# A change to a kernel

A Trainium2 kernel in raw Bass. Each change is traced through the code before it is run; then its result is given, and at the end why.

## The inputs

From the reference program:

~~~python
kernel_name = 'mk_adaln_ffn_d2_seqx_r8_e472f6'
~~~

The reference program's inputs, by name, type and shape:

~~~text
x: float32 [32, 128, 128]
cond_1024: float32 [32, 128]
L0_cond_gate_w: float32 [384, 4]
L0_cond_gate_b: float32 [4]
L0_cond_time_w: float32 [128, 8]
L0_cond_time_b: float32 [8]
L0_cond_ew1: float32 [4, 128, 512]
L0_cond_eb1: float32 [4, 512]
L0_cond_ew2: float32 [4, 512, 128]
L0_cond_eb2: float32 [4, 128]
L0_cond_sw1: float32 [128, 512]
L0_cond_sb1: float32 [512]
L0_cond_sw2: float32 [512, 128]
L0_cond_sb2: float32 [128]
L0_ffn_w_router: float32 [128, 8]
L0_ffn_w_gating: float32 [128, 8]
L0_ffn_w_gate: float32 [8, 128, 512]
L0_ffn_w_up: float32 [8, 128, 512]
L0_ffn_w_down: float32 [8, 512, 128]
L1_cond_W_router: float32 [8, 256]
L1_cond_router_bias: float32 [8]
L1_cond_s_w1: float32 [2, 256, 128]
L1_cond_s_w3: float32 [2, 256, 128]
L1_cond_s_w2: float32 [2, 128, 256]
L1_cond_r_w1: float32 [8, 128, 128]
L1_cond_r_w2: float32 [8, 128, 128]
L1_ffn_U1: float32 [128, 32]
L1_ffn_V1: float32 [32, 512]
L1_ffn_b1: float32 [512]
L1_ffn_U2: float32 [512, 32]
L1_ffn_V2: float32 [32, 128]
L1_ffn_b2: float32 [128]
~~~

## The kernel

This version passes the check below. Parts that the changes do not touch are left out, as marked.

~~~python
from contextlib import ExitStack
import concourse.bass as bass
from concourse import mybir
ALU = mybir.AluOpType
ACT = mybir.ActivationFunctionType
F32 = mybir.dt.float32
F32R = mybir.dt.float32r
AX = mybir.AxisListType.X
P = 128
NB = 32
NT = NB * P
BLK = 512
NBLK = NT // BLK
SEG = (0, 42, 86, 128)
LATE = NBLK - 3
LAG = 5
NH = LAG + 1
NS = 6
NG = 3
NZ = 4
NO = 2
WARM = 2
SM = {}
# ... lines 24 to 30 left out
SMALL = _at
SOON = SM["m2"][1]
AW = 1024
BW = 1536
UP = 2048
DN = 1536
FW = 1184
BIG = 3e38
FULL, SMALL_GROUPS, WIDE = 12, 8, 2
NGRP = FULL + SMALL_GROUPS
NPAIR = 4 * NGRP
def group_order():
    rows = [(4 * i, 4 if i < FULL else 2 if i < NGRP - WIDE else 3, i) for i in range(NGRP)]
    of = {"F": rows[:FULL], "H": rows[FULL:NGRP - WIDE], "T": rows[NGRP - WIDE:]}
    return [of[c].pop(0) for c in "HFFFHFTFFHFTFFHFFHFH"]
def group_slots():
    slots = [4 * i + j + 1 for i in range(FULL) for j in range(4)]
    for i in range(SMALL_GROUPS):
        a = 4 * FULL + 2 * i + 1
        slots += [a, a + 1, a + 4 if i >= SMALL_GROUPS - WIDE else -1, -1]
    return slots
GROUPS = group_order()
FRONT = 6
UROW = 1024 + 4
DROW = 1024 + 1 + P
NR = 3
LOW = slice(64, 96)
class Item:
    def __init__(self, kind, blk, ex, f, last):
        self.kind, self.blk, self.ex, self.f, self.last = kind, blk, ex, f, last
        self.cols = GROUPS[blk][1] * P if kind == "G" else BLK
        self.whole = kind == "F" and (f % 2 == 1 and (blk, f) != (NBLK - 1, 3) if blk >= LATE else (blk, f) in ((0, 1), (2, 1)))
        self.inplace = kind in "AG"
        self.border = ex if kind == "R" and blk % 2 == 1 and blk < NBLK - 1 else 0
        self.later = self.border == 6 or (kind, blk, ex) == ("R", NBLK - 1, 5)
class Order:
    def __init__(self, sem):
        self.sem, self.at = sem, {}
    def add(self, key):
        self.at[key] = len(self.at) + 1
    def of(self, key):
        return self.sem, self.at[key]
# ... lines 73 to 83 left out
    def shared(blk):
        return [Item("S", blk, f // 2, f % 2, False) for f in range(4)]
    def routed(blk):
        return [Item("R", blk, e, 0, e == 7) for e in range(8)]
    def final(blk):
        return [Item("F", blk, 0, f, f == 3) for f in range(4)]
# ... lines 90 to 98 left out
def bc(ap, axis, shape):
    return ap.unsqueeze(axis).to_broadcast(shape)
def build(nc, x_d, small_d, pack_d, wa_d, wb_d, wc_d, wf_d, scr_d, wup_d, wdown_d, out_d):
    with ExitStack() as ctx:
        def sb(name, shape, dt=F32, c=None):
            return (c or ctx).enter_context(nc.sbuf_tensor(name, shape, dt))
        def sem(name):
            return ctx.enter_context(nc.semaphore(name))
        XT = sb("XT", [P, NBLK, BLK])
        XHL = sb("XHL", [P, NBLK, 2, BLK], F32R)
        XH, XL = XHL[:, :, 0, :], XHL[:, :, 1, :]
        XSAMPLE = XT[:, :, :].rearrange("p b n -> p (b n)").rearrange("p (s t) -> p s t", t=P)
# ... lines 111 to 113 left out
        ST = sb("ST", [P, 2, BW])
        CWB = sb("CWB", [P, 2, 4 * BLK])
        HH = sb("HH", [P, NH, BLK], F32R)
        HL = sb("HL", [P, NH, BLK], F32R)
        TMP = sb("TMP", [P, 2, BLK])
        CB = sb("CB", [P, 2, BLK])
        LR = sb("LR", [P, NB, 16])
        TP = sb("TP", [P, NB, 8])
        Gs = sb("Gs", [P, 3, NB])
        Wseg = sb("Wseg", [P, 3, 4])
        WR = sb("WR", [P, 2, 8], F32R)
        RZ = sb("RZ", [P, 2, 224], F32R)
# ... lines 126 to 128 left out
        WP = sb("WP", [P, NPAIR])
# ... lines 130 to 140 left out
        GX = sb("GX", [P, NR, BLK], F32, actx)
        GHL = sb("GHL", [P, 2, 2, BLK], F32R, actx)
        AC = sb("AC", [P, NB + 4, P], F32, actx)
        WAS = sb("WAS", [P, 2, 2, 512], F32R, actx)
        GWU = sb("GWU", [P, NR, UROW], F32R, actx)
        GWD = sb("GWD", [P, NR, DROW], F32R, actx)
        WM = sb("WM", [P, 2, BLK], F32, actx)
        actx.close()
        Hf = sb("Hf", [P, NS, BLK])
        FOLD = sb("FOLD", [P, 12, 32])
        WBH1 = sb("WBH1", [P, BW], F32R)
        WBL1 = sb("WBL1", [P, BW], F32R)
        WCH = sb("WCH", [P, UP], F32R)
        WCL = sb("WCL", [P, UP], F32R)
        V2S = sb("V2S", [P, P], F32R)
        V1S = sb("V1S", [P, BLK], F32R)
        Sg = sb("Sg", [P, NG, BLK])
        WD = sb("WD", [P, 12, 4, 32], F32R)
        U2S = sb("U2S", [P, 4, 4, 32], F32R)
        U2F = sb("U2F", [P, BLK])
        PH = sb("PH", [P, BLK], F32R)
        PS = sb("PS", [P, 2, BLK], F32R)
        QS = sb("QS", [P, BLK], F32R)
        ps = [ctx.enter_context(nc.psum_tensor(f"ps{i}", [P, BLK], F32)) for i in range(8)]
        WBH, WBL = [WBH0, WBH1], [WBL0, WBL1]
        zb, ob, ab = ps[0:NZ], ps[NZ:NZ + NO], ps[NZ + NO:8]
        def S(name):
            return sm[:, SM[name][0]:SM[name][1]]
        def col(name, i=0):
            a = SM[name][0] + i
            return sm[:, a:a + 1]
        f_x = [sem(f"f_x{i}") for i in range(NBLK)]
        f_sm, f_sm2, f_pack = sem("f_sm"), sem("f_sm2"), sem("f_pack")
        f_st = [sem("f_st0"), sem("f_st1")]
        f_wa = [sem(f"f_wa{i}") for i in range(5)]
        f_tile, f_tile2 = sem("f_tile"), sem("f_tile2")
        s_tile_hi, s_tile_lo = sem("s_tile_hi"), sem("s_tile_lo")
        f_scr = [[sem(f"f_scr{i}{g}") for g in range(2)] for i in range(2)]
        f_cw = [sem("f_cw0"), sem("f_cw1")]
        f_first = [sem(f"f_first{i}") for i in range(NBLK)]
        f_wex = [sem(f"f_wex{i}") for i in range(4)]
        f_gx, f_gu, f_gd = [[sem(f"{n}{i}") for i in range(NR)] for n in ("f_gx", "f_gu", "f_gd")]
        f_gate = [[sem(f"f_gate{p}{i}") for i in range(8)] for p in range(2)]
        f_u2 = sem("f_u2")
        f_out = [sem(f"f_out{i}") for i in range(NBLK)]
        s_zero = sem("s_zero")
        s_warm = sem("s_warm")
        s_z = sem("s_z")
        s_down = sem("s_down")
        s_small = sem("s_small")
        s_act = sem("s_act")
        s_prod = sem("s_prod")
        s_gated = sem("s_gated")
        s_hi_act, s_hi_dve = sem("s_hi_act"), sem("s_hi_dve")
# ... lines 195 to 203 left out
        s_ab, s_ph, s_ps = sem("s_ab"), sem("s_ph"), sem("s_ps")
# ... lines 205 to 220 left out
        pos = {(it.kind, it.blk, it.ex, it.f): it for it in real}
# ... lines 222 to 226 left out
        def done(kind, blk, ex, f):
            return pos[kind, blk, ex, f].d
# ... lines 229 to 233 left out
        def when(times, after=0):
            return {t + after: b for b, t in enumerate(times)}
# ... lines 236 to 264 left out
        read_q, last_mm, add_y = when(t_f, 1), when(t_f, 5), when(t_f, 6)
# ... lines 266 to 331 left out
        def hidden(it):
            if it.kind in "AGF":
                return s_act, it.n + 1
            return (s_gated, n_gated[it.n]) if it.kind == "R" else (s_prod, n_prod[it.n])
        def hidden_place(it):
            return zb[it.z[0] % NZ][:, 0:it.cols] if it.inplace else Hf[:, it.n % NS, :]
        def z_free(z):
            it, j = z_users[z]
            if it.kind == "R":
                return s_gated, n_gated[it.n]
            if it.inplace:
                return lo[it.n]
            return (s_act, it.n + 1) if j == 0 else (s_prod, n_prod[it.n])
        def sg_free(it):
            n = it.n - NG
            while n >= 0:
                if real[n].kind in "BS":
                    return hidden(real[n])
                n -= NG
            return None
# ... lines 352 to 360 left out
        def o_free(u):
            return (s_fin, u + 1) if u < n_units_ab else (s_ps, u - n_units_ab + 1)
# ... lines 363 to 366 left out
        def acc_done(t):
            return s_acc, sum(GROUPS[g][1] for g in range(min(t + 1, NGRP))) + max(0, t + 1 - NGRP)
        def acc_a(b):
            return acc_done(NGRP - 1) if b < FRONT else (s_fin, pos["A", b, 0, 3].u + 1)
        ab_of, ab_done = {}, Order(s_ab)
        small = Order(s_small)
        ph = Order(s_ph)
        w_hi, w_lo = Order(s_w_hi), Order(s_w_lo)
        scr_slots = {}
        for k in range(slots):
# ... lines 377 to 421 left out
                small.add((four[k], "four"))
            if k in four_turn:
                ab_of[four_turn[k], "logits", 1] = len(ab_of)
                small.add((four_turn[k], "logits"))
            if k in four_logit:
                ab_done.add((four_logit[k], 7))
            if k in low_rank:
                ph.add(("P", low_rank[k]))
            if k in read_q:
                ph.add(("Q", read_q[k]))
                ab_done.add(("Q", read_q[k]))
            if k in last_mm:
                ab_of["y", last_mm[k]] = len(ab_of)
                small.add(("y", last_mm[k]))
            if k in add_y:
                ab_done.add(("y", add_y[k]))
            if LAG <= k < len(items) + LAG and items[k - LAG] and items[k - LAG].kind == "F":
                if items[k - LAG].new and items[k - LAG].blk < NBLK - 1:
                    ab_of["Q", items[k - LAG].blk] = len(ab_of)
            if k in split_wb:
                w_hi.add(("B",) + split_wb[k])
                w_lo.add(("B",) + split_wb[k])
            if k in split_wc:
                w_hi.add(("C",) + split_wc[k])
                w_lo.add(("C",) + split_wc[k])
# ... lines 447 to 450 left out
        ab_user = {i: key for key, i in ab_of.items()}
        def ab_bank(key):
            return ab[ab_of[key] % 2]
        def ab_free(key):
            user = ab_user[ab_of[key] - 2]
            if user == "gl":
                user = "t"
            if user[0] == "pick":
                return s_q4, 3 + user[1]
            if user[1:2] == ("four",):
                return s_four, 1 if user[0] == "A" else 2
            if user[1:2] == ("logits",):
                user = user[0], 7
            if user[:2] == ("A", "half"):
                user = "A", 4 * user[2] + 3
            return ab_done.of(user)
        def out_place(b):
            return CB[:, b % 2, :] if b < NBLK - 2 else Sg[:, b % 2, :]
        def q_bank(b):
            if b == NBLK - 1:
                return ob[(pos["R", b, 7, 0].u + 1) % NO]
            return ab_bank(("Q", b))
        def pick_place(g):
            v = lambda a: a.rearrange("p (t e) -> p t e", e=8)
            return [v(ab_bank(("pick", g))[:, i * 128:i * 128 + 128]) for i in range(3)]
        def ph_free(key):
            before = [k for k, v in ph.at.items() if v == ph.at[key] - 1]
            if not before:
                return None
            return (s_ps, before[0][1] + 1) if before[0][0] == "P" else ab_done.of(before[0])
# ... lines 481 to 486 left out
        st_count = {key: i + 1 for fills in st_fills for i, key in enumerate(fills)}
        for key in st_fills[1]:
            st_count[key] += 1
        def st_split(key):
            if key[0] == "B":
                return w_lo.of(("B", key[1], 2))
            return [w_lo.of(("C", 0, 512)), w_lo.of(("C", 1, 512)), small.of("fold"), w_hi.of("v2")][key[1]]
# ... lines 494 to 504 left out
        def gate_place(b, ex):
            if b % 2:
                return ST[:, ex // 3, ex % 3 * BLK:ex % 3 * BLK + BLK] if ex < 6 else TMP[:, ex - 6, :]
            return CWB[:, ex // 4, (ex % 4) * BLK:(ex % 4) * BLK + BLK]
        stage_a = [ST[:, 0, 0:AW], ST[:, 1, 0:AW], CWB[:, 0, 0:AW], CWB[:, 0, AW:2 * AW], CWB[:, 1, 0:AW]]
        def tokens(it, part):
            return GHL[:, it.blk % 2, part, 0:it.cols] if it.kind == "G" else XHL[:, it.blk, part, :]
        def tokens_loaded(g):
            return f_gx[g % NR], 16 * sum(GROUPS[i][1] for i in range(g % NR, g + 1, NR))
        def up_weights(it, j):
            if it.kind in "AG":
                a = it.f * P
                wh, wl = expert_weights(0 if it.kind == "A" else it.blk % NR + 1, 0)
                return wh[:, a:a + P], wl[:, a:a + P]
            if it.kind == "B":
                a = j * 512 + it.f * P
                return WBH[it.ex % 2][:, a:a + P], WBL[it.ex % 2][:, a:a + P]
            a = it.ex * 512 + j * 256 + it.f * P if it.kind == "S" else 1024 + it.ex * P
            return WCH[:, a:a + P], WCL[:, a:a + P]
        def down_weights(it):
            if it.kind in "AG":
                a = it.f * P
                wh, wl = expert_weights(0 if it.kind == "A" else it.blk % NR + 1, 1)
                return wh[:, a:a + P], wl[:, a:a + P]
            a = 1024 + it.f * P
            return WBH[it.ex % 2][:, a:a + P], WBL[it.ex % 2][:, a:a + P]
        def expert_weights(i, h):
            if i == 0:
                return WAS[:, h, 0, :], WAS[:, h, 1, :]
            w = (GWD if h else GWU)[:, (i - 1) % NR, :]
            return w[:, 0:512], w[:, 512:1024]
        def biases(g):
            return GWU[:, g % NR, 1024:UROW].bitcast(F32)
        def result_bias(g):
            return GWD[:, g % NR, 1024:1025].bitcast(F32)
        def result_mask(g):
            return GWD[:, g % NR, 1025:DROW].bitcast(F32)
        def block_sums(b):
            return AC[:, 4 * b:4 * b + 4, :].rearrange("p s t -> p (s t)")
        def low_weights(it):
            i = 2 * it.ex + it.f if it.kind == "S" else 4 + it.ex
            return (WD[:, i, :, :] if it.kind in "SR" else U2S[:, it.f, :, :]).rearrange("p r c -> p (r c)")
        def sync_program(e):
            e.dma_start(XT[:, 0, :], x_d[:, 0:BLK]).then_inc(f_x[0], 16)
            e.dma_start(stage_a[0][:, 512:AW], wa_d[:, 512:AW]).then_inc(f_wa[1], 16)
            e.dma_start(sm[:, 0:SOON], small_d[:, 0:SOON]).then_inc(f_sm, 16)
            for b in range(1, NBLK):
                e.dma_start(XT[:, b, :], x_d[:, b * BLK:(b + 1) * BLK]).then_inc(f_x[b], 16)
            e.dma_start(stage_a[1], wa_d[:, AW:2 * AW]).then_inc(f_st[1], 16)
            for i in range(2, 5):
                e.dma_start(stage_a[i], wa_d[:, i * AW:(i + 1) * AW]).then_inc(f_wa[i], 16)
# ... lines 556 to 558 left out
            for k in range(slots):
                for b, ex in gate_slots.get(k, []):
                    if b > 1:
                        e.wait_ge(s_gated, n_gated[pos["R", b - 2, ex, 0].n])
                    elif b and ex < 6:
                        e.wait_ge(*st_split(st_fills[ex // 3][-1]))
# ... lines 565 to 572 left out
                if k in turned_a:
                    g = turned_a[k]
                    e.wait_ge(*ab_done.of(("A", "turn", g)))
                    e.dma_start(scr_d[0, g], q3[:, 0:P]).then_inc(f_scr[0][g], 16)
                    e.wait_ge(f_scr[0][g], 16)
# ... lines 578 to 621 left out
                if k in load_d:
                    g = load_d[k]
                    e.wait_ge(s_fin, pos["G", g - NR, 0, 3].u + 1)
                    load_down(e, g, found[g])
                if k in fill_b:
# ... lines 627 to 636 left out
                    else:
                        e.wait_ge(s_wa_lo, 1)
                        e.wait_ge(s_wa0_lo, 1)
                    e.dma_start(ST[:, slot, :], wb_d[ex]).then_inc(f_st[slot], 16)
                if k in turned_b:
                    g = turned_b[k]
                    e.wait_ge(*ab_done.of(("B", "turn", g)))
                    e.dma_start(scr_d[1, g], q3[:, 0:P]).then_inc(f_scr[1][g], 16)
                if k in fill_c:
# ... lines 646 to 649 left out
                    if i < 2:
                        e.dma_start(ST[:, slot, 0:1024], wc_d[:, i * 1024:i * 1024 + 1024]).then_inc(f_st[slot], 16)
                    elif i == 2:
                        e.dma_start(ST[:, slot, 0:DN], wc_d[:, UP:UP + DN]).then_inc(f_st[slot], 16)
                    else:
                        e.dma_start(ST[:, slot, 0:FW], wf_d).then_inc(f_st[slot], 16)
                if k == whole_u2:
                    e.wait_ge(s_down, last_a)
                    e.dma_start(U2F[:, :], wf_d[:, 544:1056]).then_inc(f_u2, 16)
                if k in add_y:
                    b = add_y[k]
                    e.wait_ge(*ab_done.of(("y", b)))
                    e.dma_start(out_d[:, b * BLK:b * BLK + BLK], out_place(b)).then_inc(f_out[b], 16)
                if LAG <= k < len(items) + LAG and items[k - LAG]:
                    it = items[k - LAG]
                    if it.kind == "B" and it.last and it.blk % 4 == 3 and it.ex < 7:
                        g = it.blk // 4
                        e.wait_ge(s_fin, it.u + 1)
                        src = scr_d[0, g].rearrange("(e t) k -> e (t k)", e=8)[it.ex + 1].partition_broadcast(P)
                        e.dma_start(CWB[:, g, :], src).then_inc(f_cw[g], 16)
            for b in range(NBLK):
                e.wait_ge(f_out[b], 16)
        def indices(engine, g, a, b, most):
            _, v = nc.values_load_multi_w_load_instructions(
                index[0:1, GROUPS[g][2], a:b], engines=(engine,), min_val=0, max_val=most,
                skip_runtime_bounds_check_because="the table counts 32 samples and 4 experts and is clamped")
            return v
        def sources(g):
            v = indices(mybir.EngineType.SP, g, 0, 5, NB - 1)
            expert = nc.s_assert_within(v[4], 0, 3, skip_runtime_bounds_check_because="the table counts 4 experts and is clamped")
            return v[0:GROUPS[g][1]] + (expert,)
        def load_tokens(e, g, v):
            for j in range(GROUPS[g][1]):
                e.dma_start(GX[:, g % NR, j * P:j * P + P],
                            XSAMPLE[:, bass.ds(v[j], 1), :].rearrange("p s t -> p (s t)")).then_inc(f_gx[g % NR], 16)
        def load_up(e, g, v):
            e.dma_start(GWU[:, g % NR, :].bitcast(F32),
                        wup_d[bass.ds(v[-1], 1)].rearrange("x p n -> (x p) n")).then_inc(f_gu[g % NR], 16)
        def load_down(e, g, v):
            e.dma_start(GWD[:, g % NR, :].bitcast(F32),
                        wdown_d[bass.ds(v[-1], 1)].rearrange("x p n -> (x p) n")).then_inc(f_gd[g % NR], 16)
        def tensor_program(e):
# ... lines 692 to 697 left out
            for k in range(slots):
                if k == g_gates:
# ... lines 700 to 703 left out
                    for x in range(4):
                        mm = e.matmul(bk[:, 264 + NPAIR:264 + 2 * NPAIR], S("ones")[0:NB, :], pairs[0:NB, 1, x, :],
                                      start=x == 0, stop=x == 3)
                    mm.then_inc(s_small, 1)
                if k == text + 2:
                    e.wait_ge(*ab_free("text"))
# ... lines 710 to 739 left out
                if k in four:
# ... lines 741 to 746 left out
                    for q in range(4):
                        w = RZ[:, 0 if layer == "A" else 1, 96 - 32 * q:224 - 32 * q]
                        e.matmul(bk[:, :], w, XH[:, 4 + q, :], start=q == 0, stop=False)
                        mm = e.matmul(bk[:, :], w, XL[:, 4 + q, :], start=False, stop=q == 3)
                    mm.then_inc(s_small, 1)
                if k in four_turn:
                    layer = four_turn[k]
# ... lines 754 to 756 left out
                    for t in range(4):
                        mm = e.transpose(bk[:, t * P:t * P + P], CB[:, 0, t * P:t * P + P], S("ident"))
                    mm.then_inc(s_small, 1)
                if k in turn_b:
                    g = turn_b[k]
                    e.wait_ge(*ab_free(("B", "turn", g)))
                    e.wait_ge(s_q4, 3 + g)
                    e.transpose(ab_bank(("B", "turn", g))[:, 0:P], q4[:, :], S("ident")).then_inc(s_small, 1)
                if k == fold:
                    bk = ab_bank("fold")
                    e.wait_ge(*ab_free("fold"))
                    e.wait_ge(f_st[0], 16 * st_count["C", 2])
                    e.wait_ge(f_st[1], 16 * st_count["C", 3])
                    for i in range(12):
                        mm = e.matmul(bk[:, i * 32:i * 32 + 32], ST[:, 0, i * P:i * P + P], ST[:, 1, 0:32],
                                      start=True, stop=True)
                    mm.then_inc(s_small, 1)
                if k in last_mm:
                    b = last_mm[k]
                    bk = ab_bank(("y", b))
                    e.wait_ge(*ab_free(("y", b)))
                    e.wait_ge(*ab_done.of(("Q", b)))
                    e.matmul(bk[:, :], V2S[:, :], QS[:, :], start=True, stop=True).then_inc(s_small, 1)
                if k < len(items) and items[k]:
                    up(e, items[k])
                if k == g_in:
                    bk = ab_bank("gl")
                    e.wait_ge(s_gp, 1)
                    e.matmul(bk[0:NB, 4:12], sc[:, :], S("tw"), start=True, stop=True)
                    e.wait_ge(s_seg, 1)
                    e.wait_ge(s_gw, 2)
                    terms = [(0, 0), (1, 0), (2, 0), (0, 1), (1, 1), (1, 2), (2, 2)]
                    for n, (i, j) in enumerate(terms):
                        mm = e.matmul(bk[0:NB, 0:4], Gs[:, i, :], Wseg[:, j, :], start=n == 0, stop=n == len(terms) - 1)
                    mm.then_inc(s_small, 1)
                if k == g_table:
                    bk = ab_bank("t")
                    e.wait_ge(s_pairs, 1)
                    for x in range(4):
                        mm = e.matmul(bk[:, 264:264 + NPAIR], S("sample")[0:NB, :], pairs[0:NB, 0, x, :], start=x == 0,
                                      stop=x == 3)
                    mm.then_inc(s_small, 1)
                for it in downs.get(k, ()):
                    down(e, it)
                if k == g_sort:
# ... lines 802 to 805 left out
                    e.matmul(bk[0:NB, 260:264], S("ones")[0:NB, 0:NB], small4[0:NB, 3, :], start=True,
                             stop=True).then_inc(s_small, 1)
        def up(e, it):
            for j, z in enumerate(it.z):
                if z >= NZ:
                    e.wait_ge(*z_free(z - NZ))
                elif z == NZ - 1:
                    e.wait_ge(s_warm, 1)
                if it.kind == "F":
                    if it.f == 0:
                        e.wait_ge(s_ps, it.blk + 1)
                    e.matmul(zb[z % NZ][:, :], V1S[:, it.f * P:it.f * P + P], PS[:, it.blk % 2, :], start=True,
                             stop=True).then_inc(s_z, 1)
                    continue
                o = zb[z % NZ][:, 0:it.cols]
                wh, wl = up_weights(it, j)
                fresh = it.f == 0 and j == 0 and it.ex == 0
                if it.kind == "A" and it.blk == 0 and it.f < 3:
                    e.wait_ge(*((s_wa_hi, 1) if it.f == 2 else (s_tile_hi, it.f + 1)))
                if it.kind == "G" and it.f == 0:
                    e.wait_ge(s_g_hi, it.blk + 1)
                    e.wait_ge(f_gu[it.blk % NR], 16 * (it.blk // NR + 1))
                if it.kind == "B" and it.blk == 0 and it.f == 0:
                    e.wait_ge(*w_hi.of(("B", it.ex, j)))
                if it.kind == "S" and it.blk == 0 and fresh:
                    e.wait_ge(*w_hi.of("v2"))
                    e.wait_ge(s_u2, 4)
                if fresh and it.kind == "A":
                    if it.blk < NBLK - 2:
                        e.wait_ge(s_x_hi, it.blk + 1)
                    else:
                        e.wait_ge(s_x_end, 2 * it.blk - 11)
                if fresh and it.kind == "B":
                    e.wait_ge(s_a_hi, it.blk + 1)
                if fresh and it.kind == "S":
                    e.wait_ge(s_b_hi, it.blk + 1)
                e.matmul(o, wh, tokens(it, 0), start=True, stop=False)
                if it.kind == "A" and it.blk == 0 and it.f < 3:
                    e.wait_ge(*((s_wa0_lo, 1) if it.f == 2 else (s_tile_lo, it.f + 1)))
                if it.kind == "B" and it.blk == 0 and it.f == 0:
                    e.wait_ge(*w_lo.of(("B", it.ex, j)))
                e.matmul(o, wl, tokens(it, 0), start=False, stop=False)
                if fresh and it.kind == "A":
                    if it.blk == 0:
                        e.wait_ge(s_x_lo0, 1)
                    elif it.blk < NBLK - 2:
                        e.wait_ge(s_x_lo, it.blk)
                    else:
                        e.wait_ge(s_x_end, 2 * it.blk - 10)
                if fresh and it.kind == "G":
                    e.wait_ge(s_g_lo, it.blk + 1)
                if fresh and it.kind == "B":
                    e.wait_ge(s_a_lo, it.blk + 1)
                if fresh and it.kind == "S":
                    e.wait_ge(s_b_lo, it.blk + 1)
                e.matmul(o, wh, tokens(it, 1), start=False, stop=True).then_inc(s_z, 1)
# ... lines 862 to 903 left out
        def high(e, it):
            if it.hi_act:
                e.wait_ge(*hidden(it))
                if it.n >= NH:
                    e.wait_ge(s_down, it.n - NH + 1)
                e.activation(HH[:, it.n % NH, 0:it.cols], hidden_place(it), ACT.Copy).then_inc(s_hi_act, 1)
        def scalar_program(e):
# ... lines 911 to 922 left out
            for k in range(slots):
# ... lines 924 to 954 left out
                if k in split_b:
                    b = split_b[k]
                    e.wait_ge(*acc_done(t_of["B", b, 7]))
                    e.wait_ge(s_z, pos["B", b, 7, 3].z[1] + 1)
                    e.activation(XH[:, b, :], XT[:, b, :], ACT.Copy).then_inc(s_b_hi, 1)
                if k in four_copy:
                    layer = four_copy[k]
                    e.wait_ge(*small.of((layer, "four")))
                    e.activation(CB[:, 0, :], ab_bank((layer, "four", 1))[:, :], ACT.Copy).then_inc(s_four, 1)
                if k in soft_b:
                    g = soft_b[k]
                    e.wait_ge(*ab_done.of(("B", 4 * g + 3)))
                    e.activation(pick_place(g)[0], LR[:, 16 * g:16 * g + 16, 0:8], ACT.Sigmoid).then_inc(s_exp, 1)
                if k == odds:
                    e.wait_ge(*ab_done.of(("B", 7)))
                    e.activation(pick_place(1)[0], LR[:, 16:32, 0:8], ACT.Tanh, scale=0.125).then_inc(s_odds, 1)
                if k == odds + 2:
# ... lines 972 to 975 left out
                if k in low_rank:
                    b = low_rank[k]
                    e.wait_ge(s_down, pos["R", b, 7, 0].n + 1)
                    if ph_free(("P", b)):
                        e.wait_ge(*ph_free(("P", b)))
                    e.activation(PH[:, :], ob[pos["R", b, 7, 0].u % NO][:, :], ACT.Copy).then_inc(s_ph, 1)
                if k in read_q:
                    b = read_q[k]
                    e.wait_ge(s_down, pos["F", b, 0, 3].n + 1)
                    e.wait_ge(*ph_free(("Q", b)))
                    e.activation(PH[:, :], q_bank(b)[:, :], ACT.Copy).then_inc(s_ph, 1)
                if k in split_g:
                    g = split_g[k]
                    c = slice(0, GROUPS[g][1] * P)
                    e.wait_ge(*tokens_loaded(g))
                    if g >= 2:
                        e.wait_ge(s_z, pos["G", g - 2, 0, 3].z[0] + 1)
                    e.activation(GHL[:, g % 2, 0, c], GX[:, g % NR, c], ACT.Copy).then_inc(s_g_hi, 1)
                if k < len(items) and items[k]:
                    it = items[k]
# ... lines 996 to 1009 left out
                    elif it.kind == "R":
                        e.activation(zb[z % NZ][:, :], zb[z % NZ][:, :], ACT.Gelu).then_inc(s_act, 1)
                    else:
                        if sg_free(it):
                            e.wait_ge(*sg_free(it))
                        e.activation(Sg[:, it.n % NG, :], zb[z % NZ][:, :], ACT.Silu).then_inc(s_act, 1)
                if 2 <= k <= len(items) and items[k - 2] and items[k - 2].later:
                    high(e, items[k - 2])
                if k == 1 or 5 <= k <= len(items) and k not in (high_x4, first_f) and items[k - 1] and not items[k - 1].later:
                    high(e, items[k - 1])
                for it in read.get(k, ()):
                    if it.kind == "A" and it.blk < FRONT:
                        e.wait_ge(s_down, it.n + 1)
                        e.activation(block_sums(it.blk), ob[it.u % NO][:, :], ACT.Identity,
                                     bias=col("sb2")).then_inc(s_fin, 1)
        def vector_program(e):
            n_chain = [0]
            def link(i):
                n_chain[0] += 1
                i.then_inc(s_chain, 1)
            def after():
                e.wait_ge(s_chain, n_chain[0])
# ... lines 1032 to 1115 left out
                    def before(out, number):
                        wide = bc(bc(number, 1, [NB, 5, 4]), 3, shape)
                        link(e.tensor_tensor(more, wide, upto, ALU.is_gt))
                        after()
                        link(e.tensor_reduce(out, more.rearrange("p a e j -> p a (e j)"), AX, ALU.add))
                        after()
# ... lines 1122 to 1409 left out
            for k in range(slots):
# ... lines 1411 to 1475 left out
                if k in split_wb:
# ... lines 1477 to 1481 left out
                    elif ex == 1:
                        e.wait_ge(s_a_lo, NBLK)
                        e.wait_ge(*small.of(("A", 3)))
                    e.tensor_copy(WBH[ex % 2][:, c], ST[:, ex % 2, c]).then_inc(s_w_hi, 1)
                if k in split_wc:
                    i, a = split_wc[k]
                    o = i * 1024 + a
                    e.wait_ge(f_st[i], 16 * st_count["C", i])
                    e.wait_ge(s_down, last_a)
                    e.tensor_copy(WCH[:, o:o + 512], ST[:, i, a:a + 512]).then_inc(s_w_hi, 1)
                if k == split_v1:
                    e.wait_ge(f_st[1], 16 * st_count["C", 3])
                    link(e.tensor_copy(V1S[:, :], ST[:, 1, 32:544]))
                    after()
                    e.tensor_tensor(V1S[LOW, :], ST[LOW, 1, 32:544], V1S[LOW, :].bitcast(F32), ALU.subtract).then_inc(
                        s_w_hi, 1)
                if k == folded:
# ... lines 1499 to 1502 left out
                    e.tensor_scalar(FOLD[:, 4:12, :], bk[:, 128:384].rearrange("p (i c) -> p i c", c=32), 0.25, None,
                                    ALU.mult).then_inc(s_ab, 1)
                if k == split_v2:
                    link(e.tensor_copy(V2S[:, :], ST[:, 1, 1056:1184]))
# ... lines 1507 to 1509 left out
                if k in low_rank:
                    b = low_rank[k]
                    e.wait_ge(*ph.of(("P", b)))
                    if b >= 2:
                        e.wait_ge(s_z, pos["F", b - 2, 0, 3].z[0] + 1)
                    e.scalar_tensor_tensor(out=PS[:, b % 2, :], in0=PH[:, :].bitcast(F32), scalar=col("m2"),
                                           in1=ob[pos["R", b, 7, 0].u % NO][:, :], op0=ALU.mult,
                                           op1=ALU.add).then_inc(s_ps, 1)
                if k in read_q:
                    b = read_q[k]
                    e.wait_ge(*ph.of(("Q", b)))
                    if b:
                        e.wait_ge(*small.of(("y", b - 1)))
                    e.scalar_tensor_tensor(out=QS[:, :], in0=PH[:, :].bitcast(F32), scalar=col("m2"),
                                           in1=q_bank(b)[:, :], op0=ALU.mult, op1=ALU.add).then_inc(s_ab, 1)
                if k in add_y:
                    b = add_y[k]
                    e.wait_ge(*small.of(("y", b)))
                    if 2 <= b < NBLK - 2:
                        e.wait_ge(f_out[b - 2], 16)
                    e.scalar_tensor_tensor(out=out_place(b), in0=ab_bank(("y", b))[:, :], scalar=col("b2"),
                                           in1=XT[:, b, :], op0=ALU.add, op1=ALU.add).then_inc(s_ab, 1)
                if 1 <= k <= len(items) and items[k - 1] and items[k - 1].border == 7:
                    it = items[k - 1]
                    e.wait_ge(*hidden(it))
                    e.wait_ge(s_down, it.n - NH + 1)
                    e.tensor_copy(HH[:, it.n % NH, :], Hf[:, it.n % NS, :]).then_inc(s_hi_dve, 1)
                if k < len(items) and items[k] and items[k].kind in "BS":
                    it = items[k]
                    z = it.z[1]
                    e.wait_ge(s_act, it.n + 1)
                    e.wait_ge(s_z, z + 1)
                    e.wait_ge(*lo[it.n - NS])
                    e.tensor_tensor(Hf[:, it.n % NS, :], zb[z % NZ][:, :], Sg[:, it.n % NG, :], ALU.mult).then_inc(
                        s_prod, 1)
                for g, step in soft_at.get(k, []):
# ... lines 1546 to 1556 left out
                if 1 <= k <= len(items) and items[k - 1] and not items[k - 1].whole:
# ... lines 1558 to 1560 left out
                    if not it.hi_act and it.border != 7:
                        e.wait_ge(*hidden(it))
                        if it.n >= NH:
                            e.wait_ge(s_down, it.n - NH + 1)
                        e.tensor_copy(h, f).then_inc(s_hi_dve, 1)
                    if not it.lo_pool and it.border != 5:
# ... lines 1567 to 1578 left out
        def gpsimd_program(e):
# ... lines 1580 to 1586 left out
            for k in range(slots):
                if k in split_wa:
                    i, h = split_wa[k]
                    c = slice(h * 512, h * 512 + 512)
                    wh, wl = expert_weights(i, h)
                    e.wait_ge(f_st[1] if i == 1 else f_wa[i], 16)
                    if i > NR:
                        e.wait_ge(f_wex[i - NR - 1], 32)
# ... lines 1595 to 1597 left out
                if k == split_x4:
                    e.wait_ge(f_x[4], 16)
                    e.wait_ge(s_x_hi, 5)
                    e.tensor_tensor(XL[:, 4, :], XT[:, 4, :], XH[:, 4, :].bitcast(F32), ALU.subtract).then_inc(s_x_lo, 1)
                for b in split_x.get(k, ()):
                    e.wait_ge(f_x[b], 16)
                    if b == 5:
                        e.wait_ge(s_x_hi, 5)
                    e.tensor_copy(XH[:, b, :], XT[:, b, :]).then_inc(s_x_hi, 1)
                    e.wait_ge(s_x_hi, b + 1)
                    e.tensor_tensor(XL[:, b, :], XT[:, b, :], XH[:, b, :].bitcast(F32), ALU.subtract).then_inc(s_x_lo, 1)
                if k in split_wb:
                    ex, j = split_wb[k]
# ... lines 1611 to 1615 left out
                    i, a = split_wc[k]
                    o = i * 1024 + a
                    e.wait_ge(*w_hi.of(("C", i, a)))
                    e.tensor_tensor(WCL[:, o:o + 512], ST[:, i, a:a + 512], WCH[:, o:o + 512].bitcast(F32),
                                    ALU.subtract).then_inc(s_w_lo, 1)
                if k == whole_u2 + 2:
                    e.wait_ge(f_u2, 16)
                    e.memset(U2F[:, :].rearrange("p (f r c) -> p f r c", f=4, r=4)[:, :, 3, :], 0.0).then_inc(s_u2, 1)
                if k == stack_u2:
                    u2 = ST[:, 1, 544:1056].rearrange("p (f r c) -> p f r c", f=4, r=4)
                    e.wait_ge(f_st[1], 16 * st_count["C", 3])
                    for r in range(3):
                        e.tensor_copy(U2S[:, :, r, :], u2[:, :, r, :]).then_inc(s_u2, 1)
                    e.wait_ge(s_u2, 1)
                    e.tensor_tensor(U2S[:, :, 3, :], u2[:, :, 3, :], U2S[:, :, 0, :].bitcast(F32),
                                    ALU.subtract).then_inc(s_u2, 1)
                if k == folded + 1:
                    e.wait_ge(s_fold, 1)
                    e.wait_ge(*ab_done.of("fold"))
                    for r in range(3):
                        e.tensor_copy(WD[:, :, r, :], FOLD[:, :, :]).then_inc(s_wd, 1)
# ... lines 1637 to 1639 left out
                if LAG <= k < len(items) + LAG and items[k - LAG] and items[k - LAG].kind == "G" and items[k - LAG].f == 1:
# ... lines 1641 to 1643 left out
                    if g == 0:
                        e.wait_ge(*ab_done.of("t"))
                    if g >= 2:
                        e.wait_ge(s_fin, pos["G", g - 2, 0, 3].u + 1)
                    e.wait_ge(f_gd[g % NR], 16 * (g // NR + 1))
                    e.tensor_tensor(WM[:, g % 2, 0:n * P].rearrange("p (s t) -> p s t", t=P),
# ... lines 1650 to 1688 left out
        def _(e):
            sync_program(e)
        @block.tensor
        def _(e):
            tensor_program(e)
        @block.scalar
        def _(e):
            scalar_program(e)
        @block.vector
        def _(e):
            vector_program(e)
        @block.gpsimd
        def _(e):
            gpsimd_program(e)
def kernel(**inputs):
# ... lines 1704 to 1709 left out
    def rows(w):
        return w.reshape(-1, P, w.shape[-1]).transpose(1, 0, 2).reshape(P, -1)
    def cols(v):
        return v.reshape(-1, P).T
    def every(v):
        return np.broadcast_to(v.reshape(1, -1), (P, v.size))
# ... lines 1716 to 1718 left out
    small = {
# ... lines 1720 to 1726 left out
        "odd": every(np.tile(np.r_[3:33:2, 30, 30].astype(f32), 4)),
# ... lines 1728 to 1734 left out
    small = np.concatenate([small[n] for n in SM], 1)
# ... lines 1736 to 1750 left out
    u2 = rows(np.tile(a["L1_ffn_U2"], (1, 4)))
    wf = [a["L1_ffn_U1"], np.tile(a["L1_ffn_V1"], (4, 1)), u2, np.tile(a["L1_ffn_V2"], (4, 1))]
    nc = bacc.Bacc("TRN2", target_bir_lowering=False, num_devices=1)
    arrays, args = {}, []
    for name, v in [("x", x), ("small", small), ("pack", pack), ("wa", np.concatenate(wa, 1)), ("wb", wb),
# ... lines 1756 to 1758 left out
        args.append(nc.dram_tensor(f"in_{name}_dram", v.shape, mybir.dt.from_np(v.dtype), kind="ExternalInput").ap())
    args.append(nc.dram_tensor("scratch", (2, 2, P, P), F32, kind="Internal").ap())
    args.append(nc.dram_tensor("expert_up", (4, P, UROW), F32, kind="Internal").ap())
    args.append(nc.dram_tensor("expert_down", (4, P, DROW), F32, kind="Internal").ap())
    args.append(nc.dram_tensor("out_0_dram", (P, NT), F32, kind="ExternalOutput").ap())
# ... lines 1764 to 1769 left out
~~~

## The check

Each version is built for the chip and then run in the instruction-level simulator with its race detector on. The run must end, and the outputs must be finite and agree with the reference within bounds. A version can fail by a data race, a semaphore race, a deadlock, NaN or inf, wrong values, a read of memory that it has not written, or a refusal by the build. The simulator fills memory that was never written with NaN and refuses most reads of bytes that still belong to an earlier tile.

## Change 1, to the kernel above

~~~diff
--- before.py
+++ after.py
@@ -161,6 +161,7 @@
         PH = sb("PH", [P, BLK], F32R)
         PS = sb("PS", [P, 2, BLK], F32R)
         QS = sb("QS", [P, BLK], F32R)
+        V2F = sb("V2F", [P, P])
         ps = [ctx.enter_context(nc.psum_tensor(f"ps{i}", [P, BLK], F32)) for i in range(8)]
         WBH, WBL = [WBH0, WBH1], [WBL0, WBL1]
         zb, ob, ab = ps[0:NZ], ps[NZ:NZ + NO], ps[NZ + NO:8]
@@ -182,6 +183,7 @@
         f_gx, f_gu, f_gd = [[sem(f"{n}{i}") for i in range(NR)] for n in ("f_gx", "f_gu", "f_gd")]
         f_gate = [[sem(f"f_gate{p}{i}") for i in range(8)] for p in range(2)]
         f_u2 = sem("f_u2")
+        s_v2 = sem("s_v2")
         f_out = [sem(f"f_out{i}") for i in range(NBLK)]
         s_zero = sem("s_zero")
         s_warm = sem("s_warm")
@@ -432,8 +434,12 @@
                 ab_done.add(("Q", read_q[k]))
             if k in last_mm:
                 ab_of["y", last_mm[k]] = len(ab_of)
+                if last_mm[k] == NBLK - 1:
+                    small.add(("first half", NBLK - 1))
                 small.add(("y", last_mm[k]))
             if k in add_y:
+                if add_y[k] == NBLK - 1:
+                    ab_done.add(("first half", NBLK - 1))
                 ab_done.add(("y", add_y[k]))
             if LAG <= k < len(items) + LAG and items[k - LAG] and items[k - LAG].kind == "F":
                 if items[k - LAG].new and items[k - LAG].blk < NBLK - 1:
@@ -539,6 +545,8 @@
             return GWD[:, g % NR, 1024:1025].bitcast(F32)
         def result_mask(g):
             return GWD[:, g % NR, 1025:DROW].bitcast(F32)
+        HALVES = (slice(0, BLK // 2), slice(BLK // 2, BLK))
+        last_q = PH[:, :].bitcast(F32)
         def block_sums(b):
             return AC[:, 4 * b:4 * b + 4, :].rearrange("p s t -> p (s t)")
         def low_weights(it):
@@ -658,8 +666,13 @@
                     e.dma_start(U2F[:, :], wf_d[:, 544:1056]).then_inc(f_u2, 16)
                 if k in add_y:
                     b = add_y[k]
-                    e.wait_ge(*ab_done.of(("y", b)))
-                    e.dma_start(out_d[:, b * BLK:b * BLK + BLK], out_place(b)).then_inc(f_out[b], 16)
+                    if b == NBLK - 1:
+                        for c, key in zip(HALVES, ("first half", "y")):
+                            e.wait_ge(*ab_done.of((key, b)))
+                            e.dma_start(out_d[:, b * BLK:b * BLK + BLK][:, c], out_place(b)[:, c]).then_inc(f_out[b], 16)
+                    else:
+                        e.wait_ge(*ab_done.of(("y", b)))
+                        e.dma_start(out_d[:, b * BLK:b * BLK + BLK], out_place(b)).then_inc(f_out[b], 16)
                 if LAG <= k < len(items) + LAG and items[k - LAG]:
                     it = items[k - LAG]
                     if it.kind == "B" and it.last and it.blk % 4 == 3 and it.ex < 7:
@@ -668,7 +681,7 @@
                         src = scr_d[0, g].rearrange("(e t) k -> e (t k)", e=8)[it.ex + 1].partition_broadcast(P)
                         e.dma_start(CWB[:, g, :], src).then_inc(f_cw[g], 16)
             for b in range(NBLK):
-                e.wait_ge(f_out[b], 16)
+                e.wait_ge(f_out[b], 32 if b == NBLK - 1 else 16)
         def indices(engine, g, a, b, most):
             _, v = nc.values_load_multi_w_load_instructions(
                 index[0:1, GROUPS[g][2], a:b], engines=(engine,), min_val=0, max_val=most,
@@ -775,8 +788,14 @@
                     b = last_mm[k]
                     bk = ab_bank(("y", b))
                     e.wait_ge(*ab_free(("y", b)))
-                    e.wait_ge(*ab_done.of(("Q", b)))
-                    e.matmul(bk[:, :], V2S[:, :], QS[:, :], start=True, stop=True).then_inc(s_small, 1)
+                    if b == NBLK - 1:
+                        e.wait_ge(s_v2, 3)
+                        for c, ready in zip(HALVES, (ph.of(("Q", b)), ab_done.of(("Q", b)))):
+                            e.wait_ge(*ready)
+                            e.matmul(bk[:, c], V2F[:, :], last_q[:, c], start=True, stop=True).then_inc(s_small, 1)
+                    else:
+                        e.wait_ge(*ab_done.of(("Q", b)))
+                        e.matmul(bk[:, :], V2S[:, :], QS[:, :], start=True, stop=True).then_inc(s_small, 1)
                 if k < len(items) and items[k]:
                     up(e, items[k])
                 if k == g_in:
@@ -983,7 +1002,11 @@
                     b = read_q[k]
                     e.wait_ge(s_down, pos["F", b, 0, 3].n + 1)
                     e.wait_ge(*ph_free(("Q", b)))
-                    e.activation(PH[:, :], q_bank(b)[:, :], ACT.Copy).then_inc(s_ph, 1)
+                    if b == NBLK - 1:
+                        c = HALVES[0]
+                        e.activation(last_q[:, c], q_bank(b)[:, c], ACT.Copy).then_inc(s_ph, 1)
+                    else:
+                        e.activation(PH[:, :], q_bank(b)[:, :], ACT.Copy).then_inc(s_ph, 1)
                 if k in split_g:
                     g = split_g[k]
                     c = slice(0, GROUPS[g][1] * P)
@@ -1517,18 +1540,30 @@
                                            op1=ALU.add).then_inc(s_ps, 1)
                 if k in read_q:
                     b = read_q[k]
-                    e.wait_ge(*ph.of(("Q", b)))
-                    if b:
-                        e.wait_ge(*small.of(("y", b - 1)))
-                    e.scalar_tensor_tensor(out=QS[:, :], in0=PH[:, :].bitcast(F32), scalar=col("m2"),
-                                           in1=q_bank(b)[:, :], op0=ALU.mult, op1=ALU.add).then_inc(s_ab, 1)
+                    if b == NBLK - 1:
+                        c = HALVES[1]
+                        e.wait_ge(s_down, pos["F", b, 0, 3].n + 1)
+                        e.wait_ge(*ab_done.of(("Q", b - 1)))
+                        e.tensor_copy(last_q[:, c], q_bank(b)[:, c]).then_inc(s_ab, 1)
+                    else:
+                        e.wait_ge(*ph.of(("Q", b)))
+                        if b:
+                            e.wait_ge(*small.of(("y", b - 1)))
+                        e.scalar_tensor_tensor(out=QS[:, :], in0=PH[:, :].bitcast(F32), scalar=col("m2"),
+                                               in1=q_bank(b)[:, :], op0=ALU.mult, op1=ALU.add).then_inc(s_ab, 1)
                 if k in add_y:
                     b = add_y[k]
-                    e.wait_ge(*small.of(("y", b)))
-                    if 2 <= b < NBLK - 2:
-                        e.wait_ge(f_out[b - 2], 16)
-                    e.scalar_tensor_tensor(out=out_place(b), in0=ab_bank(("y", b))[:, :], scalar=col("b2"),
-                                           in1=XT[:, b, :], op0=ALU.add, op1=ALU.add).then_inc(s_ab, 1)
+                    if b == NBLK - 1:
+                        for c, key in zip(HALVES, ("first half", "y")):
+                            e.wait_ge(*small.of((key, b)))
+                            e.scalar_tensor_tensor(out=out_place(b)[:, c], in0=ab_bank(("y", b))[:, c], scalar=col("b2"),
+                                                   in1=XT[:, b, c], op0=ALU.add, op1=ALU.add).then_inc(s_ab, 1)
+                    else:
+                        e.wait_ge(*small.of(("y", b)))
+                        if 2 <= b < NBLK - 2:
+                            e.wait_ge(f_out[b - 2], 16)
+                        e.scalar_tensor_tensor(out=out_place(b), in0=ab_bank(("y", b))[:, :], scalar=col("b2"),
+                                               in1=XT[:, b, :], op0=ALU.add, op1=ALU.add).then_inc(s_ab, 1)
                 if 1 <= k <= len(items) and items[k - 1] and items[k - 1].border == 7:
                     it = items[k - 1]
                     e.wait_ge(*hidden(it))
@@ -1622,6 +1657,13 @@
                     e.wait_ge(f_u2, 16)
                     e.memset(U2F[:, :].rearrange("p (f r c) -> p f r c", f=4, r=4)[:, :, 3, :], 0.0).then_inc(s_u2, 1)
                 if k == stack_u2:
+                    e.memset(V2F[:, :], 0.0).then_inc(s_v2, 1)
+                    e.wait_ge(s_v2, 1)
+                    e.wait_ge(f_st[1], 16 * st_count["C", 3])
+                    e.tensor_copy(V2F[0:32, :], ST[0:32, 1, 1056:1184]).then_inc(s_v2, 1)
+                    e.wait_ge(s_v2, 2)
+                    e.tensor_copy(V2F[96:P, :], ST[96:P, 1, 1056:1184]).then_inc(s_v2, 1)
+                    e.wait_ge(s_v2, 3)
                     u2 = ST[:, 1, 544:1056].rearrange("p (f r c) -> p f r c", f=4, r=4)
                     e.wait_ge(f_st[1], 16 * st_count["C", 3])
                     for r in range(3):
~~~

### Trace

1. Hunks in order.
- `V2F = sb("V2F", [P, P])`: 512 bytes per partition, after `QS`.
- `s_v2`: a new semaphore.
- Plan: `small` and `ab_done` each gain `("first half", 7)` before `("y", 7)`.
- `HALVES` (columns 0:256, 256:512) and `last_q`, an F32 view of `PH`.
- Sync: block 7's store becomes two DMAs on `f_out[7]`, and the tail waits for 32.
- Tensor: block 7's y becomes two fp32 matmuls from `V2F` and `last_q`.
- Scalar: `read_q` of block 7 copies half 0 of `q_bank(7)` to `last_q`.
- Vector: `read_q` of block 7 copies half 1; `add_y` becomes two halves.
- Gpsimd: at `stack_u2` it builds `V2F` from `ST[:, 1, 1056:1184]`.

2. Where does `V2F` lie? The printed `actx` tensors total 6144+8192+18432+8192+12336+13836+4096 = 71228 bytes. After `actx.close()`, `Hf` to `QS` total 12288+1536+6144+6144+8192+8192+512+2048+6144+6144+2048+2048+2048+4096+2048 = 69632. `V2F` ends at 70144, within the closed area, so the peak does not grow. If nothing else is in `actx`, it overlays `WM[:, 1, :]` (from about 69180); the block that opens `actx` is left out, and an extra tensor there would move the overlap earlier, towards `GWD`.

3. Is the `V2F` memset ordered after the last use of `WM` or `GWD`? It stands before `e.wait_ge(f_st[1], 16 * st_count["C", 3])`, so that wait does not help it. Before the C3 fill, `st_split(("C", 1))` is `w_lo.of(("C", 1, 512))`, which gpsimd itself produces; gpsimd must therefore be past that split when it reaches `stack_u2`, or its existing C3 wait could never be met. That split waited `w_hi.of(("C", 1, 512))` from the vector engine, whose copy waits `s_down, last_a`, with the slot-1 expert split and its `e.wait_ge(s_a_lo, NBLK)` behind it. All eight A results are split by then, including the blocks that need the accumulated G groups through `acc_done`. The use of `WM` ends at `s_fin`, as gpsimd's `e.wait_ge(s_fin, pos["G", g - 2, 0, 3].u + 1)` shows. Through the printed links the memset comes last.

4. Who fills `V2F`, and in what order? Memset raises `s_v2` to 1, waited; rows 0:32 raise it to 2, waited; rows 96:128 raise it to 3, waited. Rows 32:96 stay zero. Each value can come from only one producer, and the semaphore covers the cross-core ordering the Trainium skill's GPSIMD page asks for. Tensor waits `s_v2, 3`. Both sources are F32 SBUF, legal for this engine, and the C3 fill covers columns 0:1184.

5. Can a gate load overwrite `ST[:, 1, 1056:1184]` during the new copies? `gate_place(1, 5)` is `ST[:, 1, 1024:1536]`. The old `u2[:, :, 3, :]` read reaches columns 1024:1056, the same DMA's target, and is the last `stack_u2` instruction. The new copies finish before it is issued, because of `e.wait_ge(s_v2, 3)`. The order that protects that subtraction also protects the copies; part of the gate code's wait list is left out. No separate exposure appears.

6. Is the arithmetic the same? `U2S` holds high U2 in row groups 0 to 2 and low U2 in group 3. Old `V2S` is high V2 except `LOW`, which is the remainder, and `QS` splits q by `m2`. The result is V2·(q0+q3) to high precision. The new one multiplies full V2 in groups 0 and 3 by unrounded q0 and q3, with zero in groups 1 and 2. For block 7 only f=1 is `whole`; `U2F` has group 3 zeroed and full U2 in group 0, so q0+q3 still holds. Groups 1 and 2 of q are written and finite, so zero weights add zero.

7. Do counts agree? `small`: tensor increments `s_small` for the first half, then for y, as added. `ab_done`: the vector engine increments once for Q7 (`tensor_copy`), then for first half and y. `ph`: one scalar increment for Q7. `ab_of` gets no new entry, so banks are unchanged. Sync waits the two keys in turn, and 16+16 meets the final 32; no intermediate wait uses `f_out[7]`.

8. Are the writes to `PH` safe? Scalar keeps `ph_free(("Q", 7))`. The vector engine writes columns 256:512 after `ab_done.of(("Q", 6))`, which closes Q6's read of `PH`. The P7 read is closed by `s_ps`: tensor waits `e.wait_ge(s_ps, it.blk + 1)` before block 7's F items, and the vector engine waits `s_down` for the last F item. Scalar's earlier full-width writes were already waited through `ph.of`. The two halves are disjoint.

9. Are the removed waits still needed? `small.of(("y", b - 1))` protected `QS`, which block 7 no longer writes. The vector engine's `ph.of(("Q", 7))` is replaced by the same `s_down` wait scalar uses, so the read of q is complete. No cycle appears: at this slot the old chain already depended on that `s_down` through scalar.

10. Can the y matmuls read early? Half 0 waits `ph.of`, half 1 waits `ab_done.of(("Q", 7))`. The bank is guarded by `ab_free(("y", 7))`. The second `start=True` clears written-bits over the bank, not data, as the Trainium skill's PSUM page says; `fold` already puts twelve such matmuls in one bank before a read. Fp32 operands match existing uses such as `S("ones")`.

11. Is there a bank conflict? Scalar and vector now read the two halves of `q_bank(7)` with no order between them, and the vector engine may read y columns 0:256 while tensor writes 256:512. The PSUM page says such accesses in one bank and quadrant collide on hardware, reads included. The bytes are disjoint. Whether the simulator's detector works by bytes or by bank is not settled by the printed code. A hint exists: `ab_free` treats `("A", "half")` as free only at `4 * user[2] + 3`, while `small` has per-block A keys, which suggests one bank filled piecemeal; its lines are left out. This stays open as the main risk.

12. Is output placement safe? `out_place(7)` is `Sg[:, 1, :]`, written in disjoint halves and stored after each half's `s_ab`. The first write follows the final F `s_down`, past all B and S use of `Sg`. This closes.

13. Weighing: every byte-level order, count and value closes. The riskiest new access is the pair of unordered same-bank PSUM accesses; by bytes it is closed by the disjoint `HALVES`, by bank it is not. A bank-level detector would give a data race; otherwise the version passes. The forecast is a pass, with that reservation.

Verdict before the run: it passes the check (chance of passing: 69 in 100).

### Result

The version failed with a data race.

~~~text
PsumBankConflict: PSUM bank conflict (core 0): DVE READ(ps4) and the earlier Activation READ(ps4) both use PSUM bank 4, partitions 0-31, and nothing orders them: the earlier instruction is Activation instruction #1008 and engine DVE is only synchronized with Activation instructions through #1007.
Prior Instruction I-10121 : ACT Activation wait:S[s_ab]>=26 out=[dt.float32@PH_set:[[512, 128], [1, 256]]] in=[dt.float32@ps4_set:[[512, 128], [1, 256]], 0, 1, 0] func=ActivationFunctionType.Copy  update:S[s_ph]++1
Current Instruction I-13275 : DVE TensorCopy wait:S[s_ab]>=26 out=[dt.float32@PH_set+256:[[512, 128], [1, 256]]] in=[dt.float32@ps4_set+256:[[512, 128], [1, 256]]]  update:S[s_ab]++1
~~~

## Trying a fix

Step 11 already found this fault, and step 13 left it open. `ps4` is `q_bank(7)`; Activation #1008 reads columns 0:256 and the DVE `TensorCopy` reads from `+256`, both behind only `S[s_ab]>=26`. The y bank has the same slip: its second matmul is unordered against the first add's read.

~~~diff
--- before.py
+++ after.py
@@ -791,7 +791,7 @@
                     if b == NBLK - 1:
                         e.wait_ge(s_v2, 3)
-                        for c, ready in zip(HALVES, (ph.of(("Q", b)), ab_done.of(("Q", b)))):
+                        for c, ready, o in zip(HALVES, (ph.of(("Q", b)), ab_done.of(("Q", b))), (bk, q_bank(b))):
                             e.wait_ge(*ready)
-                            e.matmul(bk[:, c], V2F[:, :], last_q[:, c], start=True, stop=True).then_inc(s_small, 1)
+                            e.matmul(o[:, c], V2F[:, :], last_q[:, c], start=True, stop=True).then_inc(s_small, 1)
                     else:
                         e.wait_ge(*ab_done.of(("Q", b)))
@@ -1543,5 +1543,5 @@
                     if b == NBLK - 1:
                         c = HALVES[1]
-                        e.wait_ge(s_down, pos["F", b, 0, 3].n + 1)
+                        e.wait_ge(*ph.of(("Q", b)))
                         e.wait_ge(*ab_done.of(("Q", b - 1)))
                         e.tensor_copy(last_q[:, c], q_bank(b)[:, c]).then_inc(s_ab, 1)
@@ -1555,7 +1555,7 @@
                     b = add_y[k]
                     if b == NBLK - 1:
-                        for c, key in zip(HALVES, ("first half", "y")):
+                        for c, key, o in zip(HALVES, ("first half", "y"), (ab_bank(("y", b)), q_bank(b))):
                             e.wait_ge(*small.of((key, b)))
-                            e.scalar_tensor_tensor(out=out_place(b)[:, c], in0=ab_bank(("y", b))[:, c], scalar=col("b2"),
+                            e.scalar_tensor_tensor(out=out_place(b)[:, c], in0=o[:, c], scalar=col("b2"),
                                                    in1=XT[:, b, c], op0=ALU.add, op1=ALU.add).then_inc(s_ab, 1)
                     else:
~~~

The vector copy now follows the scalar read through `ph.of(("Q", 7))`, which carries the old `s_down` wait. The second y matmul writes `q_bank(7)` only after both reads of it are counted, while the first add reads the other bank. All counts stay as they were and no memory is added. What remains is a hidden fault after the reported instruction, such as in the new fp32 matmuls or the `V2F` overlay; that seems unlikely. Chance of passing: 87 in 100.

The patched version passed the check.

The run confirms the patched order as a whole, in the simulator; the patched version was not run on a chip. No run tested any hunk alone, nor showed the y pair as a fault. "both behind only `S[s_ab]>=26`" is false: each copy also followed a wait on `s_down`. The patch cures the fault and gives up the overlap of the two q copies, while the second y matmul may still overlap the first add.

## Why change 1 failed

The PSUM page of the Trainium skill sets the measure: bank and 32-partition quadrant, two reads included, whatever the bytes. Before the change, `e.wait_ge(*ph.of(("Q", b)))` put the vector engine's read of `q_bank(b)` after scalar's, and the one y matmul came whole before its add. On a chip, overlapping reads by these two engines were measured raising `PSUM_COLLISION`, with wrong data.

The trace in hindsight. Step 11 found the pair and the page's rule, then left it open: "Whether the simulator's detector works by bytes or by bank is not settled by the printed code." The page's rule already covered this pair, so it was the measure to use. The step's "hint" from `("A", "half")` was an inference from names, not a test. Step 13 then forecast a pass with the bank question open.

Step 9 is the other weak step. It treats `ph.of(("Q", 7))` as replaced because both engines wait the same `s_down`. That covers tensor's write of q and leaves the two readers unordered. The deleted wait and the new waits, set side by side, show it.

Step 11's second pair, vector reading y columns 0:256 while tensor writes 256:512 in one bank, is also real by that rule, though no run reported it. The patched version does not have it, since its second half goes to `q_bank(7)`, whose two readers tensor has waited for by then.

To carry over. When a PSUM tile's work is split by columns between two engines, check order per bank and 32-partition quadrant, reads against reads included, and ask of each removed wait whether it also ordered two readers.
